# A change to a kernel

A Trainium2 kernel in Tile for eight cores. Each change is traced through the code before it is run; then its result is given, and at the end why.

## The inputs

From the reference program:

~~~python
kernel_name = 'mk_perceiver_d1_seqx_r2_eb7e4a'
~~~

The reference program's inputs, by name, type and shape, before any split over the cores:

~~~text
x: bfloat16 [8, 64, 512]
ctx_1024: bfloat16 [8, 1601, 512]
L0_xattn_Wq: bfloat16 [512, 512]
L0_xattn_bq: bfloat16 [512]
L0_xattn_Wkv: bfloat16 [512, 1024]
L0_xattn_bkv: bfloat16 [1024]
L0_xattn_Wproj: bfloat16 [512, 512]
L0_xattn_bproj: bfloat16 [512]
L0_attn_WQ: bfloat16 [16, 512, 64]
L0_attn_WK: bfloat16 [16, 512, 64]
L0_attn_WV_down: bfloat16 [16, 512, 64]
L0_attn_WV_up: bfloat16 [16, 64, 512]
L0_ffn_Wg: bfloat16 [512, 8]
L0_ffn_bg: bfloat16 [8]
L0_ffn_W1: bfloat16 [8, 512, 2048]
L0_ffn_b1: bfloat16 [8, 2048]
L0_ffn_W2: bfloat16 [8, 2048, 512]
L0_ffn_b2: bfloat16 [8, 512]
~~~

## The kernel

This version passes the check below. Parts that the changes do not touch are left out, as marked.

~~~python
from concourse import mybir
import concourse.bass as bass
BF = mybir.dt.bfloat16
F32 = mybir.dt.float32
I32 = mybir.dt.int32
ALU = mybir.AluOpType
ACT = mybir.ActivationFunctionType
AX = mybir.AxisListType
GROUPS = [list(range(8))]
RANKS = ("core_a", "core_b", "hbm")
FMIN = -3.4028234663852886e38
LN_EXP_SET = 6
CAP = 256
DEN_LO, DEN_HI = 1e-30, 1e35
def input_shard_spec():
    return {
        "x": (RANKS, None, None),
        "ctx_1024": (RANKS, None, None),
        "L0_ffn_W1": (RANKS, None, None),
        "L0_ffn_W2": (RANKS, None, None),
        "L0_ffn_b1": (RANKS, None),
        "L0_ffn_b2": (RANKS, None),
    }
def kernel(tc, ins, outs):
    nc = tc.nc
    V, S, G, T, SP = nc.vector, nc.scalar, nc.gpsimd, nc.tensor, nc.sync
    KG = [(1536, 1, 65), (0, 4, 128), (512, 4, 128), (1024, 4, 128)]
    with (
        tc.tile_pool(name="one", bufs=1) as one,
        tc.tile_pool(name="work", bufs=2) as work,
        tc.tile_pool(name="ps_a", bufs=3, space=bass.MemoryType.PSUM) as psa,
        tc.tile_pool(name="ps_b", bufs=2, space=bass.MemoryType.PSUM) as psb,
        tc.tile_pool(name="ps_c", bufs=2, space=bass.MemoryType.PSUM) as psc,
        tc.tile_pool(name="ps_d", bufs=1, space=bass.MemoryType.PSUM) as psd,
    ):
        def sb(name, shape, dt=BF, tag=None):
            return one.tile(shape, dt, name=name, tag=tag or name)
        def wk_(name, shape, dt=BF):
            return work.tile(shape, dt, name=name, bufs=2 if name == "cT" else 1)
        def pa(shape, dt=F32):
            return psa.tile(shape, dt, name="pa")
        def pb(shape, dt=F32):
            return psb.tile(shape, dt, name="pb")
        def pc(shape, dt=F32):
            return psc.tile(shape, dt, name="pc")
        def after(a, b):
            tc.add_manual_dep(a.ins, b.ins.name, mybir.DependencyInfo(mybir.DependencyClass.NoSync, mybir.DependencyReason.DATA), reason="order")
        def row(ap):
            return ap.rearrange("(o c) -> o c", o=1)
        S.add_instruction(mybir.InstLoadActFuncSet(name=nc.get_next_instruction_name(), act_func_set_id=LN_EXP_SET, engine=mybir.EngineType.Activation, ins=[], outs=[]))
        av = psd.tile([128, 512], F32, name="av")
        line = [None]
        def kept(inst):
            if line[0] is not None:
                if line[0] is not True:
                    after(inst, line[0])
                line[0] = inst
        def mm(*args, **kw):
            kept(T.matmul(*args, **kw))
        def flp(*args):
            kept(T.transpose(*args))
        def keep_busy(n, to, rhs):
            for _ in range(n):
                mm(to[:, 0:rhs.shape[1]], wz[:], rhs, start=True, stop=True, skip_group_check=True)
        ctx = ins["ctx_1024"][0]
        Wkv = ins["L0_xattn_Wkv"].rearrange("(k p) c -> p k c", p=128)
        ctx_sb = [sb(f"ctx{g}", [kw, nt, 512]) for g, (_, nt, kw) in enumerate(KG)]
        def load_ctx(g):
            r0, nt, kw = KG[g]
            SP.dma_start(out=ctx_sb[g][:], in_=ctx[r0:r0 + nt * kw, :].rearrange("(p t) d -> p t d", t=nt))
        wk = sb("wk", [128, 4, 512])
        wv = sb("wv", [128, 4, 512])
        wq = sb("wq", [128, 4, 512])
        bqT = sb("bqT", [128, 4])
        x_sb = sb("x_sb", [64, 512])
        bpj = sb("bpj", [64, 512])
        load_ctx(0)
        load_ctx(1)
        SP.dma_start(out=x_sb[:], in_=ins["x"][0])
        for h in range(2):
            SP.dma_start(out=wk[:, :, 256 * h:256 * h + 256], in_=Wkv[:, :, 256 * h:256 * h + 256])
        SP.dma_start(out=wq[:], in_=ins["L0_xattn_Wq"].rearrange("(k p) c -> p k c", p=128))
        SP.dma_start(out=bqT[:], in_=ins["L0_xattn_bq"].rearrange("(m p) -> p m", p=128))
        SP.dma_start(out=wv[:], in_=Wkv[:, :, 512:1024])
        load_ctx(2)
        load_ctx(3)
        wp = sb("wp", [128, 4, 512])
        SP.dma_start(out=wp[:], in_=ins["L0_xattn_Wproj"].rearrange("(k p) c -> p k c", p=128))
        SP.dma_start(out=bpj[:], in_=row(ins["L0_xattn_bproj"]).to_broadcast([64, 512]))
        bvT = sb("bvT", [128, 4])
        SP.dma_start(out=bvT[:], in_=ins["L0_xattn_bkv"][512:1024].rearrange("(k p) -> p k", p=128))
        def headw(name, key):
            t = one.tile([128, 4, 16, 64], BF, name=name, tag=name)
            for k in range(4):
                SP.dma_start(out=t[:, k], in_=ins[key].rearrange("n (k p) d -> k p n d", k=4)[k])
            return t
        wU = sb("wU", [128, 8, 512])
        SP.dma_start(out=wU[:], in_=ins["L0_attn_WV_up"].rearrange("(q h) d e -> (h d) q e", h=2))
        wK = headw("wK", "L0_attn_WK")
        wQ = headw("wQ", "L0_attn_WQ")
        wD = headw("wD", "L0_attn_WV_down")
        wg = sb("wg", [128, 4, 8])
        SP.dma_start(out=wg[:], in_=ins["L0_ffn_Wg"].rearrange("(k p) e -> p k e", k=4))
        bg = sb("bg", [64, 8])
        SP.dma_start(out=bg[:], in_=row(ins["L0_ffn_bg"]).to_broadcast([64, 8]))
        w1 = sb("w1", [128, 4, 2048])
        SP.dma_start(out=w1[:], in_=ins["L0_ffn_W1"][0].rearrange("(k p) h -> p k h", k=4))
        b1 = sb("b1", [128, 16])
        SP.dma_start(out=b1[:], in_=ins["L0_ffn_b1"][0].rearrange("(p k) -> p k", k=16))
        b2 = sb("b2", [128, 512])
        G.memset(b2[:], 0.0)
        SP.dma_start(out=b2[0:1], in_=ins["L0_ffn_b2"][:, :])
        w2 = sb("w2", [128, 16, 512])
        SP.dma_start(out=w2[:], in_=ins["L0_ffn_W2"][0].rearrange("(p k) c -> p k c", k=16))
        wz = sb("wz", [128, 128])
        V.memset(wz[:], 0.0)
        ident = sb("ident", [128, 128])
        G.memset(ident[:], 0.0)
        G.affine_select(out=ident[:], in_=ident[:], compare_op=ALU.not_equal, fill=1.0, base=0, pattern=[[-1, 128]], channel_multiplier=1)
        qT = sb("qT", [128, 4, 64])
        ones1 = sb("ones1", [128, 128])
        G.memset(ones1[:], 0.0)
        G.memset(ones1[0:1], 1.0)
        eps = sb("eps", [128, 1], F32)
        G.memset(eps[:], 1e-5)
        va = []
        for g, (_, nt, kw) in enumerate(KG):
            t = sb(f"va{g}", [kw, nt, 16, 33])
            G.memset(t[:, :, :, 32:33], 1.0)
            va.append(t)
        def ln_stats(src, n, tag, behind_of):
            st = sb(tag + "_st", [n, 6], F32)
            after(V.bn_stats(out=st[:], in_=src), behind_of)
            mv = sb(tag + "_mv", [n, 2], F32)
            V.bn_aggr(out=mv[:], in_=st[:])
            return mv
        def rsqrt(out, src, bias=0.0):
            n = src.shape[0]
            S.activation(out, src, ACT.Ln, bias=eps[0:n])
            S.activation(out, out, ACT.Exp, scale=-0.5, bias=bias)
        xn1T = sb("xn1T", [128, 4, 64])
        def q_in():
            xps = pb([128, 4, 64], BF)
            for k in range(4):
                flp(xps[:, k, :], xn1[:, k * 128:(k + 1) * 128], ident[0:64, 0:64])
            V.tensor_copy(xn1T[:], xps[:])
        def q_proj():
            qps = pb([128, 4, 64])
            for m in range(4):
                for k in range(4):
                    mm(qps[:, m, :], wq[:, k, m * 128:(m + 1) * 128], xn1T[:, k, :], start=(m == 0 and k == 0), stop=(k == 3), skip_group_check=True)
            V.tensor_tensor(out=qT[:], in0=qps[:], in1=bqT[:].unsqueeze(2).to_broadcast([128, 4, 64]), op=ALU.add)
        scale = 32 ** -0.5
        kT = [sb(f"kT{g}", [128, 4, nt * kw]) for g, (_, nt, kw) in enumerate(KG)]
        marks = {}
        behind = []
        def scores(u, negmax=None):
            kw = KG[u[0][0]][2]
            n = len(u)
            pt = work.tile([128, 2, 1024], BF, name="pt", bufs=2)
            bank = [(pb, pc)[i // 2]([128, 2, 256]) for i in range(4)]
            for j, (g, t) in enumerate(u):
                for m in range(4):
                    for i in range(4):
                        hs = slice(32 * i, 32 * i + 32)
                        mm(bank[i][0:kw, j, m * 64:(m + 1) * 64], kT[g][hs, m, t * kw:(t + 1) * kw], qT[hs, m, :],
                                 start=(j == 0 and m == 0), stop=True, skip_group_check=True)
            for i in range(4):
                if negmax is not None:
                    sel, mT = negmax
                    for j in range(n):
                        for m in range(4):
                            mm(bank[i][0:kw, j, m * 64:(m + 1) * 64], sel[:, 2 * m + i // 2, 0:kw], mT[:, (i % 2) * 64:(i % 2) * 64 + 64], start=False, stop=True, skip_group_check=True)
                marks["act"] = S.activation(pt[0:kw, 0:n, i * 256:(i + 1) * 256], bank[i][0:kw, 0:n, :], ACT.Exp, scale=scale)
            return pt
        def attend(u, j, pt, first, last):
            g, t = u[j]
            kw = KG[g][2]
            for a in range(2):
                for i in range(4):
                    p = 4 * a + i
                    for h in range(2):
                        m = 2 * a + h
                        mm(av[64 * h:64 * h + 64, p * 33:p * 33 + 33], pt[0:kw, j, i * 256 + m * 64:i * 256 + m * 64 + 64], va[g][0:kw, t, 4 * m + i, :],
                           start=(first and p == 0), stop=last, skip_group_check=True)
        cTs = {}
        def flip(g, t, pool=pa, cp=V.tensor_copy):
            kw = KG[g][2]
            if g not in cTs:
                cTs[g] = wk_("cT", [128, 4, 4, 128])
            ps = pool([128, 4, 128], BF)
            for k in range(4):
                flp(ps[:, k, 0:kw], ctx_sb[g][:, t, k * 128:(k + 1) * 128], ident[0:kw, 0:kw])
            return cp(cTs[g][:, :, t, 0:kw], ps[:, :, 0:kw])
        def keys(g, between={}):
            _, nt, kw = KG[g]
            n = nt * kw
            for m in range(4):
                between.get(m, lambda: None)()
                ps = pa([128, 512])
                for k in range(4):
                    rhs = cTs[g][:, k, :, :].rearrange("p t c -> p (t c)")[:, 0:n]
                    mm(ps[:, 0:n], wk[:, k, m * 128:(m + 1) * 128], rhs, start=(k == 0), stop=(k == 3))
                (V.tensor_copy if m % 2 == 0 else S.copy)(kT[g][:, m, :], ps[:, 0:n])
        def values(g, t):
            kw = KG[g][2]
            ps = pa([128, 512])
            for k in range(4):
                mm(ps[0:kw, :], cTs[g][:, k, t, 0:kw], wv[:, k, :], start=(k == 0), stop=(k == 3))
            marks["dve"] = V.tensor_copy(va[g][:, t, :, 0:32], ps[0:kw].rearrange("p (h d) -> p h d", d=32))
        UNITS = [[(0, 0)]] + [[(g, t), (g, t + 1)] for g in (1, 2, 3) for t in (0, 2)]
        line[0] = True
        keep_busy(30, av, wz[:])
        flip(0, 0)
        for t in range(4):
            flipped = flip(1, t, (pb, pc)[t // 2], (S.copy, V.tensor_copy)[t % 2])
        mv1 = ln_stats(x_sb[:], 64, "ln1", flipped)
        r1 = sb("r1", [64, 1], F32)
        rsqrt(r1[:], mv1[:, 1:2])
        xn1 = sb("xn1", [64, 512])
        V.tensor_scalar(out=xn1[:], in0=x_sb[:], scalar1=mv1[:, 0:1], scalar2=r1[:], op0=ALU.subtract, op1=ALU.mult)
        keys(0)
        keys(1, {2: q_in, 3: q_proj})
        def unit(n, last):
            u = UNITS[n]
            pt = scores(u)
            if n > 1:
                for j in range(len(UNITS[n - 1])):
                    attend(UNITS[n - 1], j, last, False, False)
            ahead = u[0][0] in (1, 2)
            final = ahead and u[-1][1] == 3
            for j, (g, t) in enumerate(u):
                if ahead and not (final and j):
                    flip(g + 1, t)
                    if final:
                        flip(g + 1, 3)
                values(g, t)
                if n == 1 and j == 0:
                    attend(UNITS[0], 0, last, True, False)
                if final and j == 0:
                    keys(g + 1)
            behind.append(dict(marks, pe=line[0]))
            return pt
# ... lines 244 to 272 left out
        G.affine_select(out=upto[:], in_=upto[:], compare_op=ALU.is_ge, fill=0.0, base=0, pattern=[[1, 128]], channel_multiplier=-1)
# ... lines 274 to 276 left out
        own = sb("own", [128, 4, 128])
# ... lines 278 to 296 left out
        wpc, wpm = centre(wp, 4, "wp", [0, 0, 1, 1])
        wUc, wUm = centre(wU, 8, "wU", [1, 2, 2, 2, 3, 3, 4, 4], 1.0 / 16)
        xb = sb("xb", [64, 512], F32)
        G.tensor_tensor(out=xb[:], in0=x_sb[:], in1=bpj[:], op=ALU.add)
        mvb = ln_stats(xb[:], 64, "xb", behind[3]["dve"])
        V.tensor_scalar(out=xb[:], in0=xb[:], scalar1=mvb[:, 0:1], scalar2=None, op0=ALU.subtract)
# ... lines 303 to 309 left out
        for m in range(4):
            flp(xrp[:, m, :], xb[:, m * 128:(m + 1) * 128], identf[0:64, 0:64])
        xrT = sb("xrT", [128, 4, 64], F32)
        V.tensor_tensor(out=xrT[:], in0=xrp[:], in1=bws[:].unsqueeze(2).to_broadcast([128, 4, 64]), op=ALU.add)
        pt = unit(len(UNITS) - 1, pt)
        for j in range(2):
            attend(UNITS[-1], j, pt, False, j == 1)
        B4 = [128, 4, 64]
        B8 = [128, 8, 64]
        rec = sb("rec", [128, 8], F32)
        aoT = sb("aoT", [128, 2, 128])
        x1T = sb("x1T", B4, F32)
        x2T = sb("x2T", B4, F32)
        x2c = sb("x2c", [64, 512], F32)
        pay = sb("pay", [64, 273], F32)
        vd = sb("vd", B8)
        x1b = sb("x1b", B4)
        x2b = sb("x2b", B4)
        def bc(ap, n):
            return ap.unsqueeze(1).to_broadcast([ap.shape[0], n, ap.shape[1]])
        def cross_out(busy=None):
            ao = wk_("ao", [128, 8, 32])
            avv = av[:, 0:264].rearrange("p (g c) -> p g c", c=33)
            V.reciprocal(rec[:], avv[:, :, 32])
            V.tensor_tensor(out=ao[:], in0=avv[:, :, 0:32], in1=rec[:].unsqueeze(2).to_broadcast([128, 8, 32]), op=ALU.mult)
            if busy:
                busy(BUSY[0], wz[:])
            for b in range(2):
                aops = pa([128, 128], BF)
# ... lines 339 to 349 left out
        def mean_square(sq, out, cols):
            for k in range(4):
                mm(out, sq[:, k, :], cols, start=(k == 0), stop=(k == 3)) if cols.shape[1] == 1 else \
                    mm(out, cols, sq[:, k, :], start=(k == 0), stop=(k == 3))
        def headproj(w, ps, p0, p1, first=True):
            for pr in range(p0, p1):
                for k in range(4):
                    mm(ps[:, pr - p0, :], w[:, k, 2 * pr:2 * pr + 2, :].rearrange("p n d -> p (n d)"), x1b[:, k, :],
                       start=(first and pr == p0 and k == 0), stop=(k == 3), skip_group_check=True)
        def resid(r2):
            rp = wk_("rp", [128, 64], F32)
            G.tensor_scalar(out=rp[:], in0=r2[:], scalar1=1.0, scalar2=None, op0=ALU.add)
            dn = wk_("dn", B4, F32)
            G.tensor_tensor(out=dn[:], in0=x1T[:], in1=bc(rp[:], 4), op=ALU.mult)
            return dn
        def finish(dn, busy=None):
            dl = pa(B4)
            for pr in range(8):
                for m in range(4):
                    mm(dl[:, m, :], wUc[:, pr, m * 128:(m + 1) * 128], vd[:, pr, :], start=(pr == 0 and m == 0), stop=(pr == 7), skip_group_check=True)
            V.tensor_tensor(out=x2b[:], in0=dl[:], in1=dn[:], op=ALU.add)
            V.tensor_tensor(out=x2T[:], in0=dl[:], in1=dn[:], op=ALU.add)
            sq = wk_("csq", B4)
            S.activation(sq[:], x2b[:], ACT.Square)
            if busy:
                busy(BUSY[3], wz[:])
            xb = [pc([64, 2, 128], BF) for _ in range(2)]
            for m in range(4):
                flp(xb[m // 2][:, m % 2, :], x2b[:, m, :], ident[:])
            lps = pa([64, 8])
            for k in range(4):
                mm(lps[:], x2b[:, k, :], wg[:, k, :], start=(k == 0), stop=(k == 3))
            vr = pa([64, 4])
            mean_square(sq, vr[:, 0:1], mean1[:, 0:1])
            fps = pa([64, 1])
            mm(fps[:], onesb[:, 0:64], okb[:], start=True, stop=True)
            r3 = wk_("r3", [64, 1], F32)
            rsqrt(r3[:], vr[:, 0:1])
            V.tensor_copy(pay[:, 272:273], fps[:])
            payb = pay[:, 0:256].bitcast(BF)
            lg = wk_("lg", [64, 8], F32)
            V.scalar_tensor_tensor(out=lg[:], in0=lps[:], scalar=r3[:], in1=bg[:], op0=ALU.mult, op1=ALU.add)
            S.activation(payb[:, 256:512], xb[1][:].rearrange("p a b -> p (a b)"), ACT.Copy, scale=r3[:])
            V.max(out=pay[:, 256:264], in_=lg[:])
            V.tensor_scalar(out=payb[:, 0:256], in0=xb[0][:].rearrange("p a b -> p (a b)"), scalar1=r3[:], scalar2=None, op0=ALU.mult)
            done = V.max_index(out=pay[:, 264:272].bitcast(mybir.dt.uint32), in_max=pay[:, 256:264], in_values=lg[:])
            xp = pb([64, 4, 128])
            for m in range(4):
                flp(xp[:, m, :], x2T[:, m, :], identf[:])
            after(V.tensor_copy(x2c[:], xp[:].rearrange("p a b -> p (a b)")), done)
            if busy:
                busy(BUSY[5], w1[:, 0, 0:512])
        BUSY = (11, 4, 9, 10, 8, 14, 3)
        spare = pc([128, 512])
        def busy(n, rhs):
            keep_busy(n, spare, rhs)
        cross_out(busy)
        kS = sb("kS", B8)
        kq = sb("kq", B8)
# ... lines 409 to 413 left out
        H = [slice(0, 4), slice(4, 8)]
# ... lines 415 to 423 left out
        V.scalar_tensor_tensor(out=rqj[:], in0=r2[:], scalar=0.125, in1=eye[:], op0=ALU.mult, op1=ALU.mult, accum_out=rq[:])
        headproj(wQ, qps[1], 4, 8)
        for i, cp in ((0, V.tensor_copy), (1, S.copy)):
# ... lines 427 to 445 left out
        V.tensor_tensor(out=dT[:], in0=dps, in1=bc(r2[:], 8), op=ALU.mult)
# ... lines 447 to 452 left out
        d2 = pa([128, 4, 2])
        for i in range(4):
            mm(d2[:, i, :], exf[:, i * 128:(i + 1) * 128], blk[:, 63:65], start=(i == 0), stop=True, skip_group_check=True)
        rr = sb("rr", [128, 8], F32)
        V.reciprocal(rr[:], d2[:].rearrange("p a b -> p (a b)"))
        rrb = sb("rrb", [128, 8])
        V.tensor_tensor(out=rrb[:], in0=rr[:], in1=dge[:], op=ALU.mult)
        nps = pb(B8)
        spare = pb([128, 512])
        busy(BUSY[4], wz[:])
        for i in range(4):
            for h in range(2):
                mm(nps[64 * h:64 * h + 64, 2 * i:2 * i + 2, :].rearrange("p a b -> p (a b)"), rrb[:, 2 * i + h:2 * i + h + 1].to_broadcast([128, 64]), ident[:],
                   start=(i == 0), stop=True, skip_group_check=True)
        for i in range(2):
            vdi = V.tensor_tensor(out=vd[:, H[i], :], in0=nps[:, H[i], :], in1=dT[:, H[i], :], op=ALU.mult)
        junk = sb("junk", [128, 4, 64])
        zc = sb("zc", [128, 2], F32)
        for i in range(2):
            after(V.tensor_scalar(out=junk[:], in0=sT[i][:], scalar1=0.0, scalar2=0.0, op0=ALU.is_equal, op1=ALU.add, accum_out=zc[:, i:i + 1]), vdi)
        V.tensor_tensor(out=zc[:, 0:1], in0=zc[:, 0:1], in1=zc[:, 1:2], op=ALU.add)
        bad = sb("bad", [128, 3, 8], F32)
        after(V.tensor_scalar(out=bad[:, 0], in0=d2[:].rearrange("p a b -> p (a b)"), scalar1=DEN_LO, scalar2=None, op0=ALU.is_ge), vdi)
        V.scalar_tensor_tensor(out=bad[:, 0], in0=d2[:].rearrange("p a b -> p (a b)"), scalar=DEN_HI, in1=bad[:, 0], op0=ALU.is_le, op1=ALU.mult)
        after(V.tensor_scalar(out=bad[:, 1], in0=rec[:], scalar1=1.0 / DEN_HI, scalar2=None, op0=ALU.is_ge), vdi)
        V.scalar_tensor_tensor(out=bad[:, 1], in0=rec[:], scalar=1.0 / DEN_LO, in1=bad[:, 1], op0=ALU.is_le, op1=ALU.mult)
        V.tensor_scalar(out=bad[:, 2], in0=bad[:, 0], scalar1=zc[:, 0:1], scalar2=None, op0=ALU.is_gt)
        V.tensor_tensor(out=bad[:, 1], in0=bad[:, 1], in1=bad[:, 2], op=ALU.min)
        okm = sb("okm", [128, 1], F32)
        V.tensor_reduce(out=okm[:], in_=bad[:, 1], axis=AX.X, op=ALU.min)
        okb = sb("okb", [128, 1])
        V.tensor_copy(okb[:], okm[:])
        finish(dn, busy)
        ev = sb("ev", [128, 4, 273], F32)
        evb = ev[:, :, 0:256].bitcast(BF)
        m8 = ev[:, :, 256:264]
        i8 = ev[:, :, 264:266].bitcast(mybir.dt.uint32)
        s1 = sb("s1", [128, 4], F32)
        sel = sb("sel", [128, 4])
        p1 = sb("p1", [128, 4], F32)
        gate = sb("gate", [128, 4], F32)
        P = sb("P", [128, 4, CAP])
        Pg = sb("Pg", [128, 4, CAP])
        xg = sb("xg", [128, 4, CAP])
        hT = [sb(f"hT{i}", [128, 8, CAP], tag=f"ctx{i + 1}") for i in range(2)]
        x2n = sb("x2n", [128, 512])
        G.memset(x2n[64:128], 0.0)
        dl9 = sb("dl9", [128, 4, 8], F32)
        gj = sb("gj", [1, 1], F32)
        zz4 = sb("zz4", [128, 4], F32)
        gd = sb("gd", [128, 4], F32)
        def exchange():
            with tc.collective(replica_groups=GROUPS, shared_outs=[ev[:]], sems=1) as cc:
                inc = cc.remote_dma_broadcast_einops(ev[:], pay[:], remote_sem=cc.sems[0], repeat="R (t p) f -> S (R p) t f", sizes={"t": 4, "p": 16})
                cc.wait_inc(cc.sems[0], inc, acquire=[ev[:]])
        def route():
            V.tensor_scalar(out=s1[:], in0=i8[:, :, 0], scalar1=pidf[:], scalar2=None, op0=ALU.is_equal)
            marks["sel"] = V.scalar_tensor_tensor(out=sel[:], in0=i8[:, :, 1], scalar=pidf[:], in1=s1[:], op0=ALU.is_equal, op1=ALU.add)
            pos = pa([128, 4])
            mm(pos[:], upto[:], sel[:], start=True, stop=False, skip_group_check=True)
            for t in range(1, 4):
                mm(pos[:, t:4], onesb[:], sel[:, 0:4 - t], start=False, stop=(t == 3), skip_group_check=True)
            marks["p1"] = V.tensor_tensor(out=p1[:], in0=pos[:], in1=sel[:], op=ALU.mult)
        def gates():
            after(V.tensor_tensor(out=dl9[:], in0=m8, in1=m8[:, :, 0:1].to_broadcast([128, 4, 8]), op=ALU.subtract), marks["sel"])
            S.activation(dl9[:], dl9[:], ACT.Exp)
            S.activation(gj[:], dl9[0:1, 0, 0:1], ACT.Gelu)
            V.tensor_reduce(out=zz4[:], in_=dl9[:], axis=AX.X, op=ALU.add)
            e2 = dl9[:, :, 1]
            V.tensor_scalar(out=gd[:], in0=e2, scalar1=1.0, scalar2=None, op0=ALU.add)
            V.scalar_tensor_tensor(out=gd[:], in0=zz4[:], scalar=1e-12, in1=gd[:], op0=ALU.mult, op1=ALU.max)
            V.reciprocal(gd[:], gd[:])
            V.tensor_tensor(out=gate[:], in0=sel[:], in1=s1[:], op=ALU.subtract)
            V.tensor_tensor(out=gate[:], in0=gate[:], in1=e2, op=ALU.mult)
            V.tensor_tensor(out=gate[:], in0=gate[:], in1=s1[:], op=ALU.add)
            V.tensor_tensor(out=gate[:], in0=gate[:], in1=gd[:], op=ALU.mult)
        def gather(p):
            for t in range(4):
                marks["p"] = V.tensor_scalar(out=P[:, t, :], in0=iotaC[:], scalar1=p[:, t:t + 1], scalar2=None, op0=ALU.is_equal)
            if line[0] is not None:
                busy(BUSY[6], w1[:, 0, 0:512])
            xps = [pb([128, 2, CAP]) for _ in range(2)]
            for t in range(4):
                for k in range(4):
                    mm(xps[k // 2][:, k % 2, :], evb[:, t, k * 128:(k + 1) * 128], P[:, t, :],
                             start=(t == 0 and k % 2 == 0), stop=(t == 3), skip_group_check=True)
            V.tensor_copy(xg[:, 0:2, :], xps[0][:])
            S.copy(xg[:, 2:4, :], xps[1][:])
        def transposed(p, PT):
            for t in range(4):
                V.tensor_scalar(out=Pg[:, t, :], in0=iotaC[:], scalar1=p[:, t:t + 1], scalar2=gate[:, t:t + 1], op0=ALU.is_equal, op1=ALU.mult)
            for c in range(2):
                ps = pa([128, 4, 128], BF)
                for t in range(4):
                    T.transpose(ps[:, t, :], Pg[:, t, c * 128:(c + 1) * 128], ident[:])
                V.tensor_copy(PT[:, c, :, :], ps[:])
        def ffn1():
            for m in range(16):
                ps = (pb, pc)[m % 2]([128, CAP])
                for k in range(4):
                    T.matmul(ps[:], w1[:, k, m::16], xg[:, k, :], start=(k == 0), stop=(k == 3))
                S.activation(hT[m // 8][:, m % 8, :], ps[:], ACT.Gelu, bias=b1[:, m:m + 1])
        DH = [(0, 320), (320, 192)]
        def ffn2(y, dh):
            c0, n = DH[dh]
            for c in range(2):
                ps = pc([128, n])
                for m in range(16):
                    T.matmul(ps[:], hT[m // 8][:, m % 8, c * 128:(c + 1) * 128], w2[:, m, c0:c0 + n], start=(m == 0), stop=False)
                T.matmul(ps[:], ones1[:], b2[:, c0:c0 + n], start=False, stop=True)
                (V.tensor_copy if c else S.copy)(y[:, c, :], ps[:])
        def residual():
            mups = pa([64, 4])
            for i in range(4):
                T.matmul(mups[:, 0:1], aoT[:, i // 2, 64 * (i % 2):64 * (i % 2) + 64], wpm[:, i:i + 1], start=(i == 0), stop=False)
            for k in range(4):
                T.matmul(mups[:, 0:1], bvT[:, k:k + 1].to_broadcast([128, 64]), wpm[:, k:k + 1], start=False, stop=False)
            for pr in range(8):
                T.matmul(mups[:, 0:1], vd[:, pr, :], wUm[:, pr:pr + 1], start=False, stop=(pr == 7))
            mu = wk_("mu", [64, 1], F32)
            V.tensor_tensor(out=mu[:], in0=mups[:, 0:1], in1=mvb[:, 0:1], op=ALU.add)
            V.tensor_scalar(out=x2n[0:64], in0=x2c[:], scalar1=mu[:], scalar2=None, op0=ALU.add)
        def moe(name, PTs, ys):
            n_pass = len(PTs)
            for i in range(n_pass):
                p = p1
                if i:
                    p = wk_("p2", [128, 4], F32)
                    V.tensor_scalar(out=p[:], in0=p1[:], scalar1=float(-CAP * i), scalar2=None, op0=ALU.add)
                gather(p)
                line[0] = None
                ffn1()
                transposed(p, PTs[i])
                if n_pass > 1:
                    for dh in range(2):
                        ffn2(ys[i][dh], dh)
            residual()
            for dh, (c0, n) in enumerate(DH):
                if n_pass == 1:
                    ffn2(ys[0][dh], dh)
                yy = one.tile([128, 4, n], BF, name=f"yy{dh}{name}", tag=f"yy{dh}")
                z = one.tile([64, n], BF, name=f"z{dh}{name}", tag=f"z{dh}")
                fin = one.tile([64, 8, n], BF, name=f"fin{dh}{name}", tag=f"fin{dh}")
                ps = [(pb, pc)[t % 2]([128, n]) for t in range(4)]
                for i in range(n_pass):
                    for c in range(2):
                        for t in range(4):
                            T.matmul(ps[t][:], PTs[i][:, c, t, :], ys[i][dh][:, c, :], start=(i == 0 and c == 0), stop=False)
                for t in range(4):
                    T.matmul(ps[t][:], own[:, t, :], x2n[:, c0:c0 + n], start=False, stop=True)
                    (V.tensor_copy if t % 2 else S.copy)(yy[:, t, :], ps[t][:])
                with tc.collective(replica_groups=GROUPS, shared_outs=[z[:]], shared_ins=[yy[:]], sems=1) as cc:
                    inc = cc.remote_dma_broadcast_einops(z[:], yy[:], remote_sem=cc.sems[0], reduce="R (S p) t n -> S (t p) n", op=ALU.add)
                    cc.wait_inc(cc.sems[0], inc, acquire=[z[:]], acquire_for_writing=[yy[:]])
                with tc.collective(replica_groups=GROUPS, shared_outs=[fin[:]], sems=1, stream=1 if dh else None) as cc:
                    inc = cc.remote_dma_broadcast_einops(fin[:], z[:], remote_sem=cc.sems[0], repeat="R p f -> S p R f")
                    cc.wait_inc(cc.sems[0], inc, acquire=[fin[:]])
                SP.dma_start(out=outs[0][:, :, c0:c0 + n].rearrange("b p f -> p b f"), in_=fin[:])
        PT1 = sb("PT1", [128, 2, 4, 128])
        y1 = [sb(f"y1{dh}", [128, 2, n]) for dh, (_, n) in enumerate(DH)]
        exchange()
        route()
        gates()
        moe("a", [PT1], [y1])
        chk = sb("chk", [128, 36])
        i8f = sb("i8f", [128, 4, 2], F32)
        after(V.tensor_copy(i8f[:], i8), marks["p"])
        eq = [sb(f"eq{i}", [128, 4, 8]) for i in range(2)]
        for i in range(2):
            V.tensor_tensor(out=eq[i][:], in0=iota8[:].unsqueeze(1).to_broadcast([128, 4, 8]), in1=i8f[:, :, i:i + 1].to_broadcast([128, 4, 8]), op=ALU.is_equal)
        V.tensor_tensor(out=chk[:, 0:32].rearrange("p (t e) -> p t e", t=4), in0=eq[0][:], in1=eq[1][:], op=ALU.add)
        after(V.tensor_scalar(out=chk[:, 32:36], in0=ev[:, :, 272], scalar1=127.5, scalar2=10.0, op0=ALU.is_lt, op1=ALU.mult), marks["p"])
        cps = pa([1, 36])
        T.matmul(cps[:], onesb[:, 0:1], chk[:], start=True, stop=True)
        cn = sb("cn", [1, 9], F32)
        V.tensor_reduce(out=cn[:, 0:8], in_=cps[:, 0:32].rearrange("p (t e) -> p e t", t=4), axis=AX.X, op=ALU.add)
        V.tensor_reduce(out=cn[:, 8:9], in_=cps[:, 32:36], axis=AX.X, op=ALU.add)
        V.tensor_scalar(out=cn[:, 8:9], in0=cn[:, 8:9], scalar1=float(CAP), scalar2=None, op0=ALU.mult)
        cm = sb("cm", [1, 1], F32)
        V.tensor_reduce(out=cm[:], in_=cn[:], axis=AX.X, op=ALU.max)
        flag = sb("flag", [1, 1], I32)
        V.tensor_scalar(out=flag[:], in0=cm[:], scalar1=CAP + 0.5, scalar2=None, op0=ALU.is_gt)
        fv = nc.values_load(flag[0:1, 0:1], min_val=0, max_val=1)
        with tc.If(fv != 0):
# ... lines 637 to 686 left out
            zz = one.tile(B8, F32, name="zz", tag="wk")
# ... lines 688 to 691 left out
            V.tensor_tensor(out=tri[:], in0=tri[:], in1=mz[:].unsqueeze(2).to_broadcast(B8), op=ALU.subtract)
            S.activation(tri[:], tri[:], ACT.Exp, scale=0.125)
            V.tensor_reduce(out=mz[:], in_=tri[:], axis=AX.X, op=ALU.add)
            V.reciprocal(mz[:], mz[:])
            V.tensor_tensor(out=tri[:], in0=tri[:], in1=bc(eye[:], 8), op=ALU.mult)
            V.tensor_tensor(out=ex[:], in0=tri[:], in1=mz[:].unsqueeze(2).to_broadcast(B8), op=ALU.mult)
            aps = pc(B8)
            T.matmul(aps[:].rearrange("p a b -> p (a b)"), blk[:], exf, start=True, stop=True)
            V.tensor_tensor(out=vd[:], in0=aps[:], in1=dT[:], op=ALU.mult)
            finish(resid(s2))
            PT2 = sb("PT2", [128, 2, 4, 128], tag="wq")
            y2 = [sb(f"y2{dh}", [128, 2, n]) for dh, (_, n) in enumerate(DH)]
            exchange()
            route()
            gates()
            moe("b", [PT1, PT2], [y1, y2])
~~~

## The check

Each version is built for the chip and then run in the instruction-level simulator with its race detector on. The run must end, and the outputs must be finite and agree with the reference within bounds. A version can fail by a data race, a semaphore race, a deadlock, NaN or inf, wrong values, a read of memory that it has not written, or a refusal by the build. The simulator fills memory that was never written with NaN and refuses most reads of bytes that still belong to an earlier tile. Tile gives a tile its slot at its first write; tiles of one tag take their slots in the order in which the code first writes them, while other ready work may be reordered; a deadlock over slots is found when the kernel is built. The race detector takes semaphore waits and drains, with what follows from them, as order. Queue order serves between TensorE's matmuls and transposes, except in the row-tile case below; on another engine it does not order a compute instruction's write after an earlier compute instruction's read, whatever the distance. It also counts as data races, when nothing orders them, two engines on one PSUM bank and 32-partition quadrant, reads included; two matmuls from different row tiles of one tiling mode into one bank and quadrant; and two Pool instructions in which different Q7 cores both read or both write the same 16 partitions, the cores being counted from each operand's start partition. A wait on an engine's compute instruction covers its earlier compute instructions. Most reads of SBUF or PSUM bytes last written under another tensor's name are refused, padding included.

## Change 1, to the kernel above

~~~diff
--- before.py
+++ after.py
@@ -75,7 +75,8 @@
         x_sb = sb("x_sb", [64, 512])
         bpj = sb("bpj", [64, 512])
         load_ctx(0)
-        load_ctx(1)
+        for h in range(2):
+            SP.dma_start(out=ctx_sb[1][:, 2 * h:2 * h + 2, :], in_=ctx[0:512, :].rearrange("(p t) d -> p t d", t=4)[:, 2 * h:2 * h + 2, :])
         SP.dma_start(out=x_sb[:], in_=ins["x"][0])
         for h in range(2):
             SP.dma_start(out=wk[:, :, 256 * h:256 * h + 256], in_=Wkv[:, :, 256 * h:256 * h + 256])
@@ -108,8 +109,7 @@
         b1 = sb("b1", [128, 16])
         SP.dma_start(out=b1[:], in_=ins["L0_ffn_b1"][0].rearrange("(p k) -> p k", k=16))
         b2 = sb("b2", [128, 512])
-        G.memset(b2[:], 0.0)
-        SP.dma_start(out=b2[0:1], in_=ins["L0_ffn_b2"][:, :])
+        SP.dma_start(out=b2[:], in_=ins["L0_ffn_b2"][0:1, :].to_broadcast([128, 512]))
         w2 = sb("w2", [128, 16, 512])
         SP.dma_start(out=w2[:], in_=ins["L0_ffn_W2"][0].rearrange("(p k) c -> p k c", k=16))
         wz = sb("wz", [128, 128])
@@ -118,9 +118,6 @@
         G.memset(ident[:], 0.0)
         G.affine_select(out=ident[:], in_=ident[:], compare_op=ALU.not_equal, fill=1.0, base=0, pattern=[[-1, 128]], channel_multiplier=1)
         qT = sb("qT", [128, 4, 64])
-        ones1 = sb("ones1", [128, 128])
-        G.memset(ones1[:], 0.0)
-        G.memset(ones1[0:1], 1.0)
         eps = sb("eps", [128, 1], F32)
         G.memset(eps[:], 1e-5)
         va = []
@@ -183,6 +180,7 @@
                         m = 2 * a + h
                         mm(av[64 * h:64 * h + 64, p * 33:p * 33 + 33], pt[0:kw, j, i * 256 + m * 64:i * 256 + m * 64 + 64], va[g][0:kw, t, 4 * m + i, :],
                            start=(first and p == 0), stop=last, skip_group_check=True)
+        UNITS = [[(0, 0)]] + [[(g, t), (g, t + 1)] for g in (1, 2, 3) for t in (0, 2)]
         cTs = {}
         def flip(g, t, pool=pa, cp=V.tensor_copy):
             kw = KG[g][2]
@@ -192,12 +190,12 @@
             for k in range(4):
                 flp(ps[:, k, 0:kw], ctx_sb[g][:, t, k * 128:(k + 1) * 128], ident[0:kw, 0:kw])
             return cp(cTs[g][:, :, t, 0:kw], ps[:, :, 0:kw])
-        def keys(g, between={}):
+        def keys(g, between={}, pools=(pa, pa, pa, pa)):
             _, nt, kw = KG[g]
             n = nt * kw
             for m in range(4):
                 between.get(m, lambda: None)()
-                ps = pa([128, 512])
+                ps = pools[m]([128, 512])
                 for k in range(4):
                     rhs = cTs[g][:, k, :, :].rearrange("p t c -> p (t c)")[:, 0:n]
                     mm(ps[:, 0:n], wk[:, k, m * 128:(m + 1) * 128], rhs, start=(k == 0), stop=(k == 3))
@@ -205,12 +203,19 @@
         def values(g, t):
             kw = KG[g][2]
             ps = pa([128, 512])
+            if (g, t) == UNITS[-1][-1]:
+                for h, cp in enumerate((V.tensor_copy, S.copy)):
+                    if h:
+                        ps = pa([128, 256])
+                    for k in range(4):
+                        mm(ps[0:kw, 0:256], cTs[g][:, k, t, 0:kw], wv[:, k, 256 * h:256 * h + 256], start=(k == 0), stop=(k == 3))
+                    cp(va[g][:, t, 8 * h:8 * h + 8, 0:32], ps[0:kw, 0:256].rearrange("p (h d) -> p h d", d=32))
+                return
             for k in range(4):
                 mm(ps[0:kw, :], cTs[g][:, k, t, 0:kw], wv[:, k, :], start=(k == 0), stop=(k == 3))
             marks["dve"] = V.tensor_copy(va[g][:, t, :, 0:32], ps[0:kw].rearrange("p (h d) -> p h d", d=32))
-        UNITS = [[(0, 0)]] + [[(g, t), (g, t + 1)] for g in (1, 2, 3) for t in (0, 2)]
         line[0] = True
-        keep_busy(30, av, wz[:])
+        keep_busy(26, av, wz[:])
         flip(0, 0)
         for t in range(4):
             flipped = flip(1, t, (pb, pc)[t // 2], (S.copy, V.tensor_copy)[t % 2])
@@ -219,8 +224,7 @@
         rsqrt(r1[:], mv1[:, 1:2])
         xn1 = sb("xn1", [64, 512])
         V.tensor_scalar(out=xn1[:], in0=x_sb[:], scalar1=mv1[:, 0:1], scalar2=r1[:], op0=ALU.subtract, op1=ALU.mult)
-        keys(0)
-        keys(1, {2: q_in, 3: q_proj})
+        keys(1, {1: lambda: keys(0, {}, (pc, pc, pb, pb)), 2: q_in, 3: q_proj})
         def unit(n, last):
             u = UNITS[n]
             pt = scores(u)
@@ -321,7 +325,7 @@
         x1T = sb("x1T", B4, F32)
         x2T = sb("x2T", B4, F32)
         x2c = sb("x2c", [64, 512], F32)
-        pay = sb("pay", [64, 273], F32)
+        pay = sb("pay", [64, 280], F32)
         vd = sb("vd", B8)
         x1b = sb("x1b", B4)
         x2b = sb("x2b", B4)
@@ -373,33 +377,31 @@
             S.activation(sq[:], x2b[:], ACT.Square)
             if busy:
                 busy(BUSY[3], wz[:])
-            xb = [pc([64, 2, 128], BF) for _ in range(2)]
+            xb = [pc([64, w, 128], BF) for w in (1, 3)]
             for m in range(4):
-                flp(xb[m // 2][:, m % 2, :], x2b[:, m, :], ident[:])
+                flp(xb[m > 0][:, max(m - 1, 0), :], x2b[:, m, :], ident[:])
             lps = pa([64, 8])
             for k in range(4):
                 mm(lps[:], x2b[:, k, :], wg[:, k, :], start=(k == 0), stop=(k == 3))
             vr = pa([64, 4])
             mean_square(sq, vr[:, 0:1], mean1[:, 0:1])
-            fps = pa([64, 1])
+            fps = pa([64, 8])
             mm(fps[:], onesb[:, 0:64], okb[:], start=True, stop=True)
             r3 = wk_("r3", [64, 1], F32)
             rsqrt(r3[:], vr[:, 0:1])
-            V.tensor_copy(pay[:, 272:273], fps[:])
+            V.tensor_copy(pay[:, 272:280], fps[:])
             payb = pay[:, 0:256].bitcast(BF)
             lg = wk_("lg", [64, 8], F32)
             V.scalar_tensor_tensor(out=lg[:], in0=lps[:], scalar=r3[:], in1=bg[:], op0=ALU.mult, op1=ALU.add)
-            S.activation(payb[:, 256:512], xb[1][:].rearrange("p a b -> p (a b)"), ACT.Copy, scale=r3[:])
+            S.activation(payb[:, 128:512], xb[1][:].rearrange("p a b -> p (a b)"), ACT.Copy, scale=r3[:])
             V.max(out=pay[:, 256:264], in_=lg[:])
-            V.tensor_scalar(out=payb[:, 0:256], in0=xb[0][:].rearrange("p a b -> p (a b)"), scalar1=r3[:], scalar2=None, op0=ALU.mult)
+            V.tensor_scalar(out=payb[:, 0:128], in0=xb[0][:].rearrange("p a b -> p (a b)"), scalar1=r3[:], scalar2=None, op0=ALU.mult)
             done = V.max_index(out=pay[:, 264:272].bitcast(mybir.dt.uint32), in_max=pay[:, 256:264], in_values=lg[:])
             xp = pb([64, 4, 128])
             for m in range(4):
                 flp(xp[:, m, :], x2T[:, m, :], identf[:])
             after(V.tensor_copy(x2c[:], xp[:].rearrange("p a b -> p (a b)")), done)
-            if busy:
-                busy(BUSY[5], w1[:, 0, 0:512])
-        BUSY = (11, 4, 9, 10, 8, 14, 3)
+        BUSY = (9, 4, 9, 10, 8, 10, 2)
         spare = pc([128, 512])
         def busy(n, rhs):
             keep_busy(n, spare, rhs)
@@ -470,20 +472,17 @@
         zc = sb("zc", [128, 2], F32)
         for i in range(2):
             after(V.tensor_scalar(out=junk[:], in0=sT[i][:], scalar1=0.0, scalar2=0.0, op0=ALU.is_equal, op1=ALU.add, accum_out=zc[:, i:i + 1]), vdi)
-        V.tensor_tensor(out=zc[:, 0:1], in0=zc[:, 0:1], in1=zc[:, 1:2], op=ALU.add)
+        G.tensor_tensor(out=zc[:, 0:1], in0=zc[:, 0:1], in1=zc[:, 1:2], op=ALU.add)
         bad = sb("bad", [128, 3, 8], F32)
-        after(V.tensor_scalar(out=bad[:, 0], in0=d2[:].rearrange("p a b -> p (a b)"), scalar1=DEN_LO, scalar2=None, op0=ALU.is_ge), vdi)
-        V.scalar_tensor_tensor(out=bad[:, 0], in0=d2[:].rearrange("p a b -> p (a b)"), scalar=DEN_HI, in1=bad[:, 0], op0=ALU.is_le, op1=ALU.mult)
-        after(V.tensor_scalar(out=bad[:, 1], in0=rec[:], scalar1=1.0 / DEN_HI, scalar2=None, op0=ALU.is_ge), vdi)
-        V.scalar_tensor_tensor(out=bad[:, 1], in0=rec[:], scalar=1.0 / DEN_LO, in1=bad[:, 1], op0=ALU.is_le, op1=ALU.mult)
-        V.tensor_scalar(out=bad[:, 2], in0=bad[:, 0], scalar1=zc[:, 0:1], scalar2=None, op0=ALU.is_gt)
-        V.tensor_tensor(out=bad[:, 1], in0=bad[:, 1], in1=bad[:, 2], op=ALU.min)
-        okm = sb("okm", [128, 1], F32)
-        V.tensor_reduce(out=okm[:], in_=bad[:, 1], axis=AX.X, op=ALU.min)
-        okb = sb("okb", [128, 1])
-        V.tensor_copy(okb[:], okm[:])
+        for i, r in enumerate((rr, rec)):
+            G.tensor_scalar(out=bad[:, i], in0=r[:], scalar1=1.0 / DEN_HI, scalar2=1.0 / DEN_LO, op0=ALU.max, op1=ALU.min)
+            G.tensor_tensor(out=bad[:, i], in0=bad[:, i], in1=r[:], op=ALU.is_equal)
+        G.tensor_tensor(out=bad[:, 1], in0=bad[:, 0], in1=bad[:, 1], op=ALU.mult)
+        G.tensor_scalar(out=bad[:, 2, 0:1], in0=zc[:, 0:1], scalar1=0.0, scalar2=None, op0=ALU.is_equal)
+        okb = sb("okb", [128, 8])
+        G.tensor_scalar(out=okb[:], in0=bad[:, 1], scalar1=bad[:, 2, 0:1], scalar2=None, op0=ALU.mult)
         finish(dn, busy)
-        ev = sb("ev", [128, 4, 273], F32)
+        ev = sb("ev", [128, 4, 280], F32)
         evb = ev[:, :, 0:256].bitcast(BF)
         m8 = ev[:, :, 256:264]
         i8 = ev[:, :, 264:266].bitcast(mybir.dt.uint32)
@@ -517,12 +516,13 @@
             after(V.tensor_tensor(out=dl9[:], in0=m8, in1=m8[:, :, 0:1].to_broadcast([128, 4, 8]), op=ALU.subtract), marks["sel"])
             S.activation(dl9[:], dl9[:], ACT.Exp)
             S.activation(gj[:], dl9[0:1, 0, 0:1], ACT.Gelu)
-            V.tensor_reduce(out=zz4[:], in_=dl9[:], axis=AX.X, op=ALU.add)
+        def gates_end():
+            after(V.tensor_reduce(out=zz4[:], in_=dl9[:], axis=AX.X, op=ALU.add), marks["p"])
             e2 = dl9[:, :, 1]
             V.tensor_scalar(out=gd[:], in0=e2, scalar1=1.0, scalar2=None, op0=ALU.add)
             V.scalar_tensor_tensor(out=gd[:], in0=zz4[:], scalar=1e-12, in1=gd[:], op0=ALU.mult, op1=ALU.max)
             V.reciprocal(gd[:], gd[:])
-            V.tensor_tensor(out=gate[:], in0=sel[:], in1=s1[:], op=ALU.subtract)
+            after(V.tensor_tensor(out=gate[:], in0=sel[:], in1=s1[:], op=ALU.subtract), marks["p"])
             V.tensor_tensor(out=gate[:], in0=gate[:], in1=e2, op=ALU.mult)
             V.tensor_tensor(out=gate[:], in0=gate[:], in1=s1[:], op=ALU.add)
             V.tensor_tensor(out=gate[:], in0=gate[:], in1=gd[:], op=ALU.mult)
@@ -558,17 +558,16 @@
             for c in range(2):
                 ps = pc([128, n])
                 for m in range(16):
-                    T.matmul(ps[:], hT[m // 8][:, m % 8, c * 128:(c + 1) * 128], w2[:, m, c0:c0 + n], start=(m == 0), stop=False)
-                T.matmul(ps[:], ones1[:], b2[:, c0:c0 + n], start=False, stop=True)
-                (V.tensor_copy if c else S.copy)(y[:, c, :], ps[:])
+                    T.matmul(ps[:], hT[m // 8][:, m % 8, c * 128:(c + 1) * 128], w2[:, m, c0:c0 + n], start=(m == 0), stop=(m == 15))
+                V.tensor_tensor(out=y[:, c, :], in0=ps[:], in1=b2[:, c0:c0 + n], op=ALU.add)
         def residual():
             mups = pa([64, 4])
             for i in range(4):
-                T.matmul(mups[:, 0:1], aoT[:, i // 2, 64 * (i % 2):64 * (i % 2) + 64], wpm[:, i:i + 1], start=(i == 0), stop=False)
+                mm(mups[:, 0:1], aoT[:, i // 2, 64 * (i % 2):64 * (i % 2) + 64], wpm[:, i:i + 1], start=(i == 0), stop=False)
             for k in range(4):
-                T.matmul(mups[:, 0:1], bvT[:, k:k + 1].to_broadcast([128, 64]), wpm[:, k:k + 1], start=False, stop=False)
+                mm(mups[:, 0:1], bvT[:, k:k + 1].to_broadcast([128, 64]), wpm[:, k:k + 1], start=False, stop=False)
             for pr in range(8):
-                T.matmul(mups[:, 0:1], vd[:, pr, :], wUm[:, pr:pr + 1], start=False, stop=(pr == 7))
+                mm(mups[:, 0:1], vd[:, pr, :], wUm[:, pr:pr + 1], start=False, stop=(pr == 7))
             mu = wk_("mu", [64, 1], F32)
             V.tensor_tensor(out=mu[:], in0=mups[:, 0:1], in1=mvb[:, 0:1], op=ALU.add)
             V.tensor_scalar(out=x2n[0:64], in0=x2c[:], scalar1=mu[:], scalar2=None, op0=ALU.add)
@@ -581,29 +580,36 @@
                     V.tensor_scalar(out=p[:], in0=p1[:], scalar1=float(-CAP * i), scalar2=None, op0=ALU.add)
                 gather(p)
                 line[0] = None
+                if not i:
+                    gates_end()
                 ffn1()
                 transposed(p, PTs[i])
                 if n_pass > 1:
                     for dh in range(2):
                         ffn2(ys[i][dh], dh)
-            residual()
             for dh, (c0, n) in enumerate(DH):
                 if n_pass == 1:
                     ffn2(ys[0][dh], dh)
                 yy = one.tile([128, 4, n], BF, name=f"yy{dh}{name}", tag=f"yy{dh}")
                 z = one.tile([64, n], BF, name=f"z{dh}{name}", tag=f"z{dh}")
                 fin = one.tile([64, 8, n], BF, name=f"fin{dh}{name}", tag=f"fin{dh}")
-                ps = [(pb, pc)[t % 2]([128, n]) for t in range(4)]
+                ps = [(pb, pa)[t % 2]([128, n]) for t in range(4)]
+                if dh:
+                    for t in range(4):
+                        T.matmul(ps[t][:], own[:, t, :], x2n[:, c0:c0 + n], start=True, stop=False)
                 for i in range(n_pass):
                     for c in range(2):
                         for t in range(4):
-                            T.matmul(ps[t][:], PTs[i][:, c, t, :], ys[i][dh][:, c, :], start=(i == 0 and c == 0), stop=False)
+                            T.matmul(ps[t][:], PTs[i][:, c, t, :], ys[i][dh][:, c, :], start=(not dh and i == 0 and c == 0), stop=(i == n_pass - 1 and c == 1))
                 for t in range(4):
-                    T.matmul(ps[t][:], own[:, t, :], x2n[:, c0:c0 + n], start=False, stop=True)
                     (V.tensor_copy if t % 2 else S.copy)(yy[:, t, :], ps[t][:])
                 with tc.collective(replica_groups=GROUPS, shared_outs=[z[:]], shared_ins=[yy[:]], sems=1) as cc:
                     inc = cc.remote_dma_broadcast_einops(z[:], yy[:], remote_sem=cc.sems[0], reduce="R (S p) t n -> S (t p) n", op=ALU.add)
                     cc.wait_inc(cc.sems[0], inc, acquire=[z[:]], acquire_for_writing=[yy[:]])
+                if not dh:
+                    zr = one.tile([64, n], BF, name=f"zr{name}", tag="zr")
+                    V.tensor_tensor(out=zr[:], in0=z[:], in1=x2n[0:64, c0:c0 + n], op=ALU.add)
+                    z = zr
                 with tc.collective(replica_groups=GROUPS, shared_outs=[fin[:]], sems=1, stream=1 if dh else None) as cc:
                     inc = cc.remote_dma_broadcast_einops(fin[:], z[:], remote_sem=cc.sems[0], repeat="R p f -> S p R f")
                     cc.wait_inc(cc.sems[0], inc, acquire=[fin[:]])
@@ -611,22 +617,24 @@
         PT1 = sb("PT1", [128, 2, 4, 128])
         y1 = [sb(f"y1{dh}", [128, 2, n]) for dh, (_, n) in enumerate(DH)]
         exchange()
+        residual()
+        busy(BUSY[5], w1[:, 0, 0:512])
         route()
         gates()
         moe("a", [PT1], [y1])
-        chk = sb("chk", [128, 36])
+        chk = sb("chk", [128, 64])
         i8f = sb("i8f", [128, 4, 2], F32)
         after(V.tensor_copy(i8f[:], i8), marks["p"])
         eq = [sb(f"eq{i}", [128, 4, 8]) for i in range(2)]
         for i in range(2):
             V.tensor_tensor(out=eq[i][:], in0=iota8[:].unsqueeze(1).to_broadcast([128, 4, 8]), in1=i8f[:, :, i:i + 1].to_broadcast([128, 4, 8]), op=ALU.is_equal)
         V.tensor_tensor(out=chk[:, 0:32].rearrange("p (t e) -> p t e", t=4), in0=eq[0][:], in1=eq[1][:], op=ALU.add)
-        after(V.tensor_scalar(out=chk[:, 32:36], in0=ev[:, :, 272], scalar1=127.5, scalar2=10.0, op0=ALU.is_lt, op1=ALU.mult), marks["p"])
-        cps = pa([1, 36])
+        after(V.tensor_scalar(out=chk[:, 32:64].rearrange("p (t e) -> p t e", t=4), in0=ev[:, :, 272:280], scalar1=127.5, scalar2=10.0, op0=ALU.is_lt, op1=ALU.mult), marks["p"])
+        cps = pa([1, 64])
         T.matmul(cps[:], onesb[:, 0:1], chk[:], start=True, stop=True)
         cn = sb("cn", [1, 9], F32)
         V.tensor_reduce(out=cn[:, 0:8], in_=cps[:, 0:32].rearrange("p (t e) -> p e t", t=4), axis=AX.X, op=ALU.add)
-        V.tensor_reduce(out=cn[:, 8:9], in_=cps[:, 32:36], axis=AX.X, op=ALU.add)
+        V.tensor_reduce(out=cn[:, 8:9], in_=cps[:, 32:64], axis=AX.X, op=ALU.add)
         V.tensor_scalar(out=cn[:, 8:9], in0=cn[:, 8:9], scalar1=float(CAP), scalar2=None, op0=ALU.mult)
         cm = sb("cm", [1, 1], F32)
         V.tensor_reduce(out=cm[:], in_=cn[:], axis=AX.X, op=ALU.max)
@@ -702,6 +710,7 @@
             PT2 = sb("PT2", [128, 2, 4, 128], tag="wq")
             y2 = [sb(f"y2{dh}", [128, 2, n]) for dh, (_, n) in enumerate(DH)]
             exchange()
+            residual()
             route()
             gates()
             moe("b", [PT1, PT2], [y1, y2])
~~~

### Trace

1. Hunks in order:
 - `ctx_sb[1]` is loaded by two DMAs.
 - `b2` becomes a 128-row broadcast, and `ones1` goes.
 - `UNITS` moves up, and `keys` gets a pool per m.
 - `values` splits (3,3) into two `pa` tiles.
 - There are 26 warm-up matmuls, and `keys(0)` is nested in `keys(1)`.
 - `pay` and `ev` grow to 280 columns. `finish` splits its transposes 1+3, `fps` has 8 columns, and a busy block leaves.
 - The validity checks move to GpSimd, with `okb` at 8 columns.
 - `gates` splits into `gates` and `gates_end`.
 - `ffn2` adds `b2` on VectorE.
 - `residual` uses `mm` and moves behind `exchange()`.
 - `moe` puts its outputs in `pb`/`pa`, starts dh=1 with `own`, and adds x2n after the reduce for dh=0 in new tile `zr`.
 - `chk` has 64 columns.

2. Context load. `[:, 2 * h:2 * h + 2, :]` for h=0,1 covers t=0..3 on both sides, rows p*4+t as before. The bytes are the same and disjoint, so this closes.

3. `b2`. The source `[0:1, :].to_broadcast([128, 512])` has the form that `row(...)` gives for `bpj`. The old `ones1` had ones in partition 0 only, so its matmul gave every row b2. The new `V.tensor_tensor(out=y[:, c, :], in0=ps[:], in1=b2[:, c0:c0 + n]` takes one PSUM and one SBUF input; the Trainium skill allows at most one PSUM tensor input on VectorE. c0 runs 0..320 and 320..512. The group now ends at m==15. No printed line still names `ones1`. The left-out lines cannot be checked.

4. `keys(1, {1: lambda: keys(0, {}, (pc, pc, pb, pb)), ...})`. Does the nesting deadlock over slots? The flips of group 1 used pb twice and pc twice, each with a copy. keys(0) then takes pc, pc, pb, pb, each waiting for a flip copy, and copies out to `kT[0]`. `q_in` and `q_proj` then take pb slots, freed by keys(0)'s m=2 and m=3 copies. pa carries only keys(1). Every wait looks backwards in the code order. `cT` has two slots, holding groups 0 and 1. Group 0's is last read by `values(0, 0)` in unit 0, before flip(2,...) in unit 1. The loop variable is local per call. Closed.

5. `values(3,3)`. h=0 writes ps columns 0:256. h=1 takes a new pa tile, hence another bank, so the VectorE and ScalarE copies do not meet. Each half starts its own group. Heads 8h..8h+7 take columns 256h..256h+255, matching d=32. The early `return` leaves `marks["dve"]` at an earlier instruction, still a valid one. `attend(UNITS[-1], 1, ...)` reads all 16 heads plus the memset column. Closed.

6. `finish`. `xb[m > 0][:, max(m - 1, 0), :]` gives m=0 to (tile 0, 0) and m=1,2,3 to (tile 1, 0..2). Outputs are payb 0:128 and 128:512, which is 3*128=384 columns. Each transpose is a contiguous even run. `pay` is written in 0:256, 256:264, 264:272 and 272:280, so all 280 words have a writer. `ev` gets f=280 under the same einops, with t=4, p=16 giving 64 rows.

7. Validity on GpSimd. The operands `rr`, `rec`, `zc`, `bad` and `okb` are all SBUF; `d2` in PSUM is no longer touched. Clamping r to [1e-35, 1e30] and testing equality gives 1 exactly inside the range, the reciprocal form of the old bounds. `bad[:, 2, 0:1]` is 1 where zc is 0. `okb` has 8 columns of 0/1, all written. Can consecutive Pool instructions race between cores? The skill warns of a read of partitions written by a different core. Here every operand starts at partition 0 with 128 rows, so each core rereads its own. zc passes from VectorE to GpSimd through a tracked dependency.

8. `mm(fps[:], onesb[:, 0:64], okb[:])` with N=8 matches `fps` [64,8]. The pa sequence is d2, dl, lps, vr, fps, mups, pos. With three slots, vr needs an earlier tile such as d2 (read by `rr`) to be released, fps follows dl, and mups takes the slot of one of lps, vr and fps. Each reader depends only on earlier work; the GpSimd chain waits for VectorE's zc, issued before. No cycle.

9. `residual()` after `exchange()`. Its inputs `aoT`, `vd`, `mvb`, `x2c`, `wpm`, `wUm`, `bvT` are written before; `x2n[64:128]` comes from the memset. `line[0]` is still a TensorE instruction there, so the `after` edges run backwards. In the If, `line[0]` is None and `kept` adds no edge. The second call follows `finish(resid(s2))`, so it sees the new vd.

10. `busy(BUSY[5], ...)` writes `spare`, the second pb tile since `spare = pb([128, 512])`. `xp` takes the slot of nps. gather's last busy frees spare before `xps` takes two pb slots. There is no circular wait; the order is the one that existed inside finish.

11. `gates_end()` runs after `gather(p)` set `marks["p"]` and before `transposed` reads `gate`. The `if not i` runs it once per moe call. sel, s1 and dl9 are unchanged between. Closed.

12. moe sums. dh=0: first start at i=0, c=0; last stop at the last pass, c=1; no x2n. dh=1: four `own` matmuls with start=True, then all others start=False, one bank per tile, on one queue. Only 2 of 3 pa slots and 2 pb slots are taken, and dh=0's copies release them. The sets are legal for one and two passes.

13. Is x2n added once for dh=0? The reduce is `R (S p) t n -> S (t p) n`, so each core's z has its own 64 rows in (t p) order, the order of pay's `(t p)` and hence of x2n[0:64]. `own`'s fill is left out, but as the same core's x2n now joins after the sum, the result equals an `own` that selects those rows. zr is [64,320], in1 `x2n[0:64, 0:320]`, both from partition 0.

14. Who orders zr? z is acquired by `wait_inc(... acquire=[z[:]]`, as `ev` is before VectorE reads it. zr is a full local write, then the source of the second broadcast, like `pay`, which is also not in `shared_ins`. In "b", zr reuses its slot after its recorded reader. Cross-core progress: z0 needs only all yy0, which needs no dh=1 work.

15. `chk[:, 32:64]` as [4,8] matches `ev[:, :, 272:280]`. `cps` is [1,64] and all 64 columns are written. Both reduces cover their ranges; a healthy count of 128 exceeds 127.5 and gives 0. SBUF growth is about 0.5 KiB (zr 640 B, ev 112 B, less ones1 256 B), small.

16. Weighing: no step ended in a fault. The riskiest new access is VectorE's read of z into zr beside the collective, closed by `acquire=[z[:]]`; the remaining doubt lies in left-out lines and in how the builder treats zr as a broadcast source. The forecast is that this version passes.

Verdict before the run: it passes the check (chance of passing: 85 in 100).

### Result

The version was refused by the build.

~~~text
AssertionError: tensor_tensor on nc.gpsimd: is_equal with in0 dt.float32, in1 dt.float32 and out dt.float32 has no Pool-engine datapath: with a floating-point out the Pool engine runs only pow, or add, subtract and mult on floating-point inputs (neuron-cc: NCC_IBIR766 "the Pool engine only supports pow/add/subtract/mult for float TensorTensor", or NCC_IXCG966 / NCC_IXCG083 when in0 is a 32- or 64-bit integer); use nc.vector.tensor_tensor
~~~

## Trying a fix

The message names one instruction form: `tensor_tensor` on GpSimd with `is_equal`, both inputs and the output float32. Pool runs only pow, add, subtract and mult there. In the loop over `(rr, rec)` the change clamps each reciprocal into `bad[:, i]` with `G.tensor_scalar`, then compares it with `r` by `G.tensor_tensor(..., op=ALU.is_equal)`. `bad`, `rr` and `rec` are all F32, so the first pass, i=0, is refused; i=1 would be too. The other new Pool `tensor_tensor` instructions use add and mult, which are allowed, and the remaining `is_equal` on Pool is a `tensor_scalar`, which the message does not name. A repair can supply the comparison on an engine that has it. VectorE does, as the message advises; only this line moves, and the clamps, products and `okb` stay on GpSimd.

~~~diff
--- before.py
+++ after.py
@@ -477,5 +477,5 @@
         for i, r in enumerate((rr, rec)):
             G.tensor_scalar(out=bad[:, i], in0=r[:], scalar1=1.0 / DEN_HI, scalar2=1.0 / DEN_LO, op0=ALU.max, op1=ALU.min)
-            G.tensor_tensor(out=bad[:, i], in0=bad[:, i], in1=r[:], op=ALU.is_equal)
+            after(V.tensor_tensor(out=bad[:, i], in0=bad[:, i], in1=r[:], op=ALU.is_equal), vdi)
         G.tensor_tensor(out=bad[:, 1], in0=bad[:, 0], in1=bad[:, 1], op=ALU.mult)
         G.tensor_scalar(out=bad[:, 2, 0:1], in0=zc[:, 0:1], scalar1=0.0, scalar2=None, op0=ALU.is_equal)
~~~

VectorE takes float comparisons, and both inputs lie in SBUF from partition 0. Two hand-overs per pass, GpSimd to VectorE and back, are tracked by Tile; the added order edge points back to `vdi`, so no cycle arises. No tile or byte is added. The build stopped early, so a later refusal may be hidden: the Pool `tensor_scalar` with `is_equal` on `zc`, or the new `zr` as a broadcast source. These weigh moderately; a pass is likelier. Chance of passing: 80 in 100.

The patched version passed the check.

The run confirms that the float32 comparison was all the build refused, and that `is_equal` in a Pool `tensor_scalar` is accepted. It does not test the edge to `vdi` alone, and the patched version was not run on a chip. The patch cures the fault for the check. It gives up an all-GpSimd range test, adding hand-overs to VectorE. A Pool `subtract`, then `tensor_scalar` with `is_equal` against 0.0, is another possible repair, which was not run.

## Why change 1 failed

The rule that decides comes from the build's message: availability on Pool goes by op, instruction form and dtype together, and for a `tensor_tensor` with a floating-point output the set is pow, or add, subtract and mult on floating-point inputs, so this comparison is outside it. Before the change these lines were protected because the range tests ran on `V`, while the printed GpSimd `tensor_tensor` calls used `add` and `mult`. The assertion stops the build, so no instruction runs.

On a chip. The build refuses this version, so no program exists and nothing reaches a chip.

The trace in hindsight. Step 7 went wrong. It checked that the operands `rr`, `rec`, `zc`, `bad` and `okb` lie in SBUF, that the Q7 cores match and that the clamp arithmetic is right. It then took each op as available on GpSimd in each instruction form, without checking op, form and dtype together. The two-tensor comparison stood in a printed line, so the gap did not rest on left-out code.

Step 8 leaves the pa sequence unfinished: it names no earlier tile whose slot pos takes. That does not alter its conclusion. Step 16 carried step 7's gap on: it placed the remaining doubt in left-out lines and in `zr`, while the fault stood in a printed line, so its forecast was not borne out.

To carry over. When elementwise work moves from VectorE to GpSimd, check each call's op together with its instruction form and dtypes: the build refuses a float32 `tensor_tensor` with `is_equal` there, while `tensor_scalar` with that comparison was accepted in the patched version.
